# Key-side attention scores with the window mask folded into the pick operand, plus shared staging storage in the prepare phase

A Trainium2 kernel in raw Bass, reviewed for correctness before it was run.

## The reference

~~~python
import numpy as np
import jax
import jax.numpy as jnp
def _softmax(x, axis=-1):
    return jax.nn.softmax(x, axis=axis)
def _gelu(x):
    return jax.nn.gelu(x, approximate=True)
def _silu(x):
    return jax.nn.silu(x)
def _sigmoid(x):
    return jax.nn.sigmoid(x)
def _layernorm(x, axis=-1, eps=1e-05):
    m = jnp.mean(x, axis=axis, keepdims=True)
    v = jnp.var(x, axis=axis, keepdims=True)
    return (x - m) / jnp.sqrt(v + eps)
def _scatter_add(tgt, idx, src, axis=0):
    return tgt.at[idx].add(src)
def _segment_sum(src, seg, n):
    return jax.ops.segment_sum(src, seg, n)
kernel_name = 'mk_prb_d2_jaxref_r8_1c5917'
def setup_inputs(seed: int=0):
    np.random.seed(seed)
    _w = jnp.asarray
    def _L0_attn_setup():
        import jax, jax.numpy as jnp
        import numpy as np
        NUM_HEADS = 16
        WINDOW = 16
        key = jax.random.key(seed)
        kx, kq, kk, kv, ko = jax.random.split(key, 5)
        B, S, D = (2, 512, 128)
        scale = 1.0 / np.sqrt(D)
        x = jax.random.normal(kx, (B, S, D), dtype=jnp.float32)
        Wq = jax.random.normal(kq, (D, D), dtype=jnp.float32) * scale
        Wk = jax.random.normal(kk, (D, D), dtype=jnp.float32) * scale
        Wv = jax.random.normal(kv, (D, D), dtype=jnp.float32) * scale
        Wo = jax.random.normal(ko, (D, D), dtype=jnp.float32) * scale
        return {'x': x, 'Wq': Wq, 'Wk': Wk, 'Wv': Wv, 'Wo': Wo}
    _L0_attn_in = _L0_attn_setup()
    def _L0_ffn_setup():
        import jax, jax.numpy as jnp
        import numpy as np
        B, L, D = (4, 64, 128)
        E, TOP_K = (16, 4)
        F = 4 * D
        key = jax.random.key(seed)
        ks = jax.random.split(key, 6)
        scale = 0.02
        return {'x': jax.random.normal(ks[0], (B, L, D), jnp.float32), 'keys': jax.random.normal(ks[1], (E, D), jnp.float32), 'w1': jax.random.normal(ks[2], (E, F, D), jnp.float32) * scale, 'b1': jnp.zeros((E, F), jnp.float32), 'w2': jax.random.normal(ks[3], (E, D, F), jnp.float32) * scale, 'b2': jnp.zeros((E, D), jnp.float32), 'rw': jax.random.normal(ks[4], (E, D), jnp.float32) * scale, 'rb': jnp.zeros((E,), jnp.float32)}
    _L0_ffn_in = _L0_ffn_setup()
    def _L1_attn_setup():
        import jax, jax.numpy as jnp
        import numpy as np
        import math
        B, S, E, H = (2, 256, 128, 16)
        D = E // H
        WINDOW = 64
        EPS = 1e-05
        def _layernorm(x, gamma, beta):
            mu = jnp.mean(x, axis=-1, keepdims=True)
            var = jnp.var(x, axis=-1, keepdims=True)
            return (x - mu) * jax.lax.rsqrt(var + EPS) * gamma + beta
        key = jax.random.key(seed)
        ks = jax.random.split(key, 5)
        return {'x': jax.random.normal(ks[0], (B, S, E), jnp.float32), 'W_qkv': jax.random.normal(ks[1], (E, 3 * E), jnp.float32) * E ** (-0.5), 'b_qkv': jax.random.normal(ks[2], (3 * E,), jnp.float32) * 0.02, 'q_gamma': jnp.ones((D,), jnp.float32), 'q_beta': jnp.zeros((D,), jnp.float32), 'k_gamma': jnp.ones((D,), jnp.float32), 'k_beta': jnp.zeros((D,), jnp.float32), 'W_out': jax.random.normal(ks[3], (E, E), jnp.float32) * E ** (-0.5), 'b_out': jax.random.normal(ks[4], (E,), jnp.float32) * 0.02}
    _L1_attn_in = _L1_attn_setup()
    def _L1_ffn_setup():
        import jax, jax.numpy as jnp
        import numpy as np
        BLOCK = 16
        _GRID = jnp.array([0.0, 0.5, 1.0, 1.5, 2.0, 3.0, 4.0, 6.0], dtype=jnp.float32)
        _MID = jnp.array([0.25, 0.75, 1.25, 1.75, 2.5, 3.5, 5.0], dtype=jnp.float32)
        def fp4_quant_dequant(x):
            shape = x.shape
            xb = x.reshape(shape[:-1] + (shape[-1] // BLOCK, BLOCK))
            scale = jnp.max(jnp.abs(xb), axis=-1, keepdims=True) / 6.0
            scale = jnp.maximum(scale, jnp.float32(1e-12))
            xn = xb / scale
            idx = jnp.searchsorted(_MID, jnp.abs(xn))
            q = _GRID[idx] * jnp.sign(xn) * scale
            return q.reshape(shape)
        def fp4_linear(x, w):
            xq = fp4_quant_dequant(x)
            wq = fp4_quant_dequant(w)
            return jnp.einsum('bsk,nk->bsn', xq, wq)
        key = jax.random.key(seed)
        k1, k2, k3, k4 = jax.random.split(key, 4)
        H, I = (128, 352)
        x = jax.random.normal(k1, (4, 512, H), dtype=jnp.float32)
        w_gate = jax.random.normal(k2, (I, H), dtype=jnp.float32) * 0.02
        w_up = jax.random.normal(k3, (I, H), dtype=jnp.float32) * 0.02
        w_down = jax.random.normal(k4, (H, I), dtype=jnp.float32) * 0.02
        return {'x': x, 'w_gate': w_gate, 'w_up': w_up, 'w_down': w_down}
    _L1_ffn_in = _L1_ffn_setup()
    _d = {'L0_attn_x': _L0_attn_in['x'], 'L0_attn_Wq': _L0_attn_in['Wq'], 'L0_attn_Wk': _L0_attn_in['Wk'], 'L0_attn_Wv': _L0_attn_in['Wv'], 'L0_attn_Wo': _L0_attn_in['Wo'], 'L0_ffn_keys': _L0_ffn_in['keys'], 'L0_ffn_w1': _L0_ffn_in['w1'], 'L0_ffn_b1': _L0_ffn_in['b1'], 'L0_ffn_w2': _L0_ffn_in['w2'], 'L0_ffn_b2': _L0_ffn_in['b2'], 'L0_ffn_rw': _L0_ffn_in['rw'], 'L0_ffn_rb': _L0_ffn_in['rb'], 'L1_attn_W_qkv': _L1_attn_in['W_qkv'], 'L1_attn_b_qkv': _L1_attn_in['b_qkv'], 'L1_attn_q_gamma': _L1_attn_in['q_gamma'], 'L1_attn_q_beta': _L1_attn_in['q_beta'], 'L1_attn_k_gamma': _L1_attn_in['k_gamma'], 'L1_attn_k_beta': _L1_attn_in['k_beta'], 'L1_attn_W_out': _L1_attn_in['W_out'], 'L1_attn_b_out': _L1_attn_in['b_out'], 'L1_ffn_w_gate': _L1_ffn_in['w_gate'], 'L1_ffn_w_up': _L1_ffn_in['w_up'], 'L1_ffn_w_down': _L1_ffn_in['w_down']}
    _x0 = _d['L0_attn_x']
    _d['L0_attn_x'] = jax.random.normal(jax.random.fold_in(jax.random.key(seed), 1), (16, 256, 128), dtype=_x0.dtype)
    del _x0
    return _d
def reference(L0_attn_x, L0_attn_Wq, L0_attn_Wk, L0_attn_Wv, L0_attn_Wo, L0_ffn_keys, L0_ffn_w1, L0_ffn_b1, L0_ffn_w2, L0_ffn_b2, L0_ffn_rw, L0_ffn_rb, L1_attn_W_qkv, L1_attn_b_qkv, L1_attn_q_gamma, L1_attn_q_beta, L1_attn_k_gamma, L1_attn_k_beta, L1_attn_W_out, L1_attn_b_out, L1_ffn_w_gate, L1_ffn_w_up, L1_ffn_w_down):
    def _L0_attn_ref(x, Wq, Wk, Wv, Wo):
        import jax, jax.numpy as jnp
        import numpy as np
        NUM_HEADS = 16
        WINDOW = 16
        B, S, D = x.shape
        H, W = (NUM_HEADS, WINDOW)
        hd = D // H
        lp = W // 2
        rp = W - lp - 1
        q = (x @ Wq.T).reshape(B, S, H, hd)
        k = (x @ Wk.T).reshape(B, S, H, hd)
        v = (x @ Wv.T).reshape(B, S, H, hd)
        kp = jnp.pad(k, ((0, 0), (lp, rp), (0, 0), (0, 0)))
        vp = jnp.pad(v, ((0, 0), (lp, rp), (0, 0), (0, 0)))
        idx = jnp.arange(S)[:, None] + jnp.arange(W)[None, :]
        kw = kp[:, idx]
        vw = vp[:, idx]
        real_pos = idx - lp
        valid = (real_pos >= 0) & (real_pos < S)
        scores = jnp.einsum('bshd,bswhd->bhsw', q, kw) / jnp.sqrt(jnp.asarray(hd, x.dtype))
        scores = jnp.where(valid[None, None, :, :], scores, -jnp.inf)
        probs = jax.nn.softmax(scores, axis=-1)
        out = jnp.einsum('bhsw,bswhd->bshd', probs, vw).reshape(B, S, D)
        return out @ Wo.T
    def _L0_ffn_ref(x, keys, w1, b1, w2, b2, rw, rb):
        import jax, jax.numpy as jnp
        import numpy as np
        B, L, D = (4, 64, 128)
        E, TOP_K = (16, 4)
        F = 4 * D
        diff = x[:, :, None, :] - keys
        dist2 = jnp.sum(diff * diff, axis=-1)
        logits = -dist2 + jnp.einsum('bld,ed->ble', x, rw) + rb
        topv, topi = jax.lax.top_k(logits, TOP_K)
        w = jax.nn.softmax(topv, axis=-1)
        hidden = jax.nn.gelu(jnp.einsum('bld,efd->blef', x, w1) + b1, approximate=False)
        exp_out = jnp.einsum('blef,edf->bled', hidden, w2) + b2
        sel = jnp.take_along_axis(exp_out, topi[..., None], axis=2)
        fused = jnp.sum(w[..., None] * sel, axis=2)
        return fused
    def _L1_attn_ref(x, W_qkv, b_qkv, q_gamma, q_beta, k_gamma, k_beta, W_out, b_out):
        import jax, jax.numpy as jnp
        import numpy as np
        import math
        B, S, E, H = (2, 256, 128, 16)
        D = E // H
        WINDOW = 64
        EPS = 1e-05
        def _layernorm(x, gamma, beta):
            mu = jnp.mean(x, axis=-1, keepdims=True)
            var = jnp.var(x, axis=-1, keepdims=True)
            return (x - mu) * jax.lax.rsqrt(var + EPS) * gamma + beta
        b, s, e = x.shape
        qkv = (x @ W_qkv + b_qkv).reshape(b, s, 3, H, D).transpose(2, 0, 3, 1, 4)
        q, k, v = (qkv[0], qkv[1], qkv[2])
        q = _layernorm(q, q_gamma, q_beta)
        k = _layernorm(k, k_gamma, k_beta)
        scores = jnp.einsum('bhqd,bhkd->bhqk', q, k) / math.sqrt(D)
        row = jnp.arange(s)[:, None]
        col = jnp.arange(s)[None, :]
        masked = (col > row) | (row - col >= WINDOW)
        scores = jnp.where(masked[None, None], -jnp.inf, scores)
        attn = jax.nn.softmax(scores, axis=-1)
        out = jnp.einsum('bhqk,bhkd->bhqd', attn, v)
        out = out.transpose(0, 2, 1, 3).reshape(b, s, e)
        return out @ W_out + b_out
    def _L1_ffn_ref(x, w_gate, w_up, w_down):
        import jax, jax.numpy as jnp
        import numpy as np
        BLOCK = 16
        _GRID = jnp.array([0.0, 0.5, 1.0, 1.5, 2.0, 3.0, 4.0, 6.0], dtype=jnp.float32)
        _MID = jnp.array([0.25, 0.75, 1.25, 1.75, 2.5, 3.5, 5.0], dtype=jnp.float32)
        def fp4_quant_dequant(x):
            shape = x.shape
            xb = x.reshape(shape[:-1] + (shape[-1] // BLOCK, BLOCK))
            scale = jnp.max(jnp.abs(xb), axis=-1, keepdims=True) / 6.0
            scale = jnp.maximum(scale, jnp.float32(1e-12))
            xn = xb / scale
            idx = jnp.searchsorted(_MID, jnp.abs(xn))
            q = _GRID[idx] * jnp.sign(xn) * scale
            return q.reshape(shape)
        def fp4_linear(x, w):
            xq = fp4_quant_dequant(x)
            wq = fp4_quant_dequant(w)
            return jnp.einsum('bsk,nk->bsn', xq, wq)
        gate = fp4_linear(x, w_gate)
        y = fp4_linear(x, w_up)
        h = jax.nn.silu(gate) * y
        return fp4_linear(h, w_down)
    x = L0_attn_x
    xn = _layernorm(x, axis=-1)
    x = x + _L0_attn_ref(xn, L0_attn_Wq, L0_attn_Wk, L0_attn_Wv, L0_attn_Wo) + _L0_ffn_ref(xn, L0_ffn_keys, L0_ffn_w1, L0_ffn_b1, L0_ffn_w2, L0_ffn_b2, L0_ffn_rw, L0_ffn_rb)
    xn = _layernorm(x, axis=-1)
    x = x + _L1_attn_ref(xn, L1_attn_W_qkv, L1_attn_b_qkv, L1_attn_q_gamma, L1_attn_q_beta, L1_attn_k_gamma, L1_attn_k_beta, L1_attn_W_out, L1_attn_b_out) + _L1_ffn_ref(xn, L1_ffn_w_gate, L1_ffn_w_up, L1_ffn_w_down)
    return x
_drawn_inputs = setup_inputs
def setup_inputs(seed=0):
    import zlib
    import numpy as np
    out = dict(_drawn_inputs(seed))
    spreads = {'L0_ffn_b1': (0.0, 0.322),
     'L0_ffn_b2': (0.0, 0.1),
     'L0_ffn_rb': (0.0, 0.8),
     'L1_attn_q_gamma': (1.0, 0.6),
     'L1_attn_q_beta': (0.0, 0.632),
     'L1_attn_k_gamma': (1.0, 0.6),
     'L1_attn_k_beta': (0.0, 2.0)}
    factors = {'L0_ffn_rw': 8.0,
     'L1_attn_b_qkv': 8.075,
     'L1_attn_b_out': 8.96,
     'L1_ffn_w_gate': 6.309,
     'L1_ffn_w_up': 6.135,
     'L1_ffn_w_down': 6.182}
    for name, (base, spread) in spreads.items():
        noise = np.random.default_rng([zlib.crc32(name.encode()), seed]).standard_normal(out[name].shape)
        drawn = base * np.exp(spread * noise) if base else spread * noise
        out[name] = jnp.asarray(drawn.astype(out[name].dtype))
    for name, factor in factors.items():
        out[name] = (out[name] * factor).astype(out[name].dtype)
    return out
~~~

## The kernel before

This version passed the check below.

Parts that the change does not touch are left out, as marked.

~~~python
import concourse.bass as bass
from concourse import mybir
from concourse.alu_op_type import AluOpType as ALU
from contextlib import ExitStack, contextmanager
FP32 = mybir.dt.float32
BF16 = mybir.dt.bfloat16
I32 = mybir.dt.int32
U32 = mybir.dt.uint32
ACT = mybir.ActivationFunctionType
AX = mybir.AxisListType
P = 128
EPS = 1e-5
NEG = -1.0e30
ROUND = 12582912.0
AHEAD = 2
QW = 64
class Chain:
    def __init__(self, eng, sem, per_turn=0):
        self.eng, self.sem, self.per_turn, self.base, self.count = eng, sem, per_turn, 0, 0
    def turn(self, i):
        self.base, self.count = i * self.per_turn, 0
    def __call__(self, ins):
        self.count += 1
        ins.then_inc(self.sem, 1)
        self.eng.wait_ge(self.sem, AHEAD + self.base + self.count)
    def apart(self, ins, passed):
        self(ins)
# ... lines 28 to 31 left out
def phase(nc):
    held = []
    engines = (nc.vector, nc.scalar, nc.gpsimd, nc.tensor, nc.sync)
    def sem(name, ahead=True):
        held.append(nc.alloc_semaphore(name))
# ... lines 37 to 41 left out
    nc.all_engine_barrier()
def bc(ap, shape):
    return ap.to_broadcast(shape)
def build(nc, io, out):
    x_d = io["L0_attn_x"].rearrange("b s d -> (b s) d")
    out_d = out.rearrange("b s d -> (b s) d")
    B, S, D = io["L0_attn_x"].shape
    T = B * S
    NT = T // P
    E, F, _ = io["L0_ffn_w1"].shape
    FC = F // P
    TOP = 4
    NS = T * TOP // P + E
    H = 16
    HD = D // H
    ctx = ExitStack()
    with ctx:
        def sb(name, shape, dt=FP32):
            return ctx.enter_context(nc.sbuf_tensor(name, shape, dt))
        def sem(name):
            return nc.alloc_semaphore(name)
        slot_x = nc.dram_tensor("slot_x", ((NS + E) * P, D), FP32, kind="Internal").ap()
        slot_y = nc.dram_tensor("slot_y", (NS * P, D), FP32, kind="Internal").ap()
        X = sb("X", [P, NT, D])
        XN = sb("XN", [P, NT, D])
        XNT = sb("XNT", [P, T])
        ident = sb("ident", [P, P])
        identb = sb("identb", [P, P], BF16)
        PA = ctx.enter_context(nc.psum_tensor("banks", [P, 8, 512], FP32))
        PS = [PA[:, i] for i in range(8)]
        topw = sb("topw", [P, NT, TOP])
        slot = sb("slot", [P, NT, TOP], I32)
        gap = sb("gap", [P, E], I32)
        wins = (Window(-8, 7, [(0, 136), (120, 136)], [0, 32, 96, 128], [0, 1, 2, 3]),
                Window(-63, 0, [(0, 128), (64, 192)], [0, 64, 128], [0, 0, 1, 2]))
        pick = sb("pick", [P, H, P], BF16)
        consts = [AttentionConstants(sb, layer, wins[layer], pick, HD) for layer in range(2)]
        I = io["L1_ffn_w_gate"].shape[0]
        wT = sb("wT", [P, 2, I])
        dT = sb("dT", [P, -(-I // P), D])
        moe = ExitStack()
        with moe:
            def sbm(name, shape, dt=FP32):
                return moe.enter_context(nc.sbuf_tensor(name, shape, dt))
            w1T = sbm("w1T", [P, E, F])
            w2T = sbm("w2T", [P, E, FC * D])
# ... lines 88 to 91 left out
            attention(nc, 0, wins[0], consts[0], X, ident, identb, PA, B,
                      XNT=XNT, pool_side=lambda sb, sem: send_rows(nc, sb, sem, XN, slot, gap, slot_x, NT, TOP))
# ... lines 94 to 97 left out
def prepare(nc, io, wins, consts, wT, dT, x_d, X, XN, XNT, ident, identb, PS, topw, slot, gap, expert_of, w1T, w2T, b1T, b2bc, slot_x, NT, NS, E, TOP):
    D, F = P, io["L0_ffn_w1"].shape[1]
    FC = F // P
    G = 4
    NG = NT // G
    ZR = 4
    BEFORE = NG // 2 + 2
    with phase(nc) as new_sem, ExitStack() as c:
        sb = lambda n, s, d=FP32: c.enter_context(nc.sbuf_tensor(n, s, d))
        sem = new_sem
        keys = sb("keys", [E, D]); rw = sb("rw", [E, D]); rb = sb("rb", [E, 1]); route_w = sb("route_w", [E, D + 1])
        key_sq = sb("key_sq", [E, D]); key_n = sb("key_n", [E, 1])
        routeT = sb("routeT", [P, E]); bias_row = sb("bias_row", [1, G, E]); ones_row = sb("ones_row", [1, P])
        stats = sb("stats", [P, NT, 6]); mv = sb("mv", [P, NT, 2])
        std = sb("std", [P, NT, 1]); rstd = sb("rstd", [P, NT, 1]); eps = sb("eps", [P, 1])
        xn_st = [sb(f"xn_st{h}", [P, G, D]) for h in range(2)]
        xnT_st = [sb(f"xnT_st{h}", [P, G * P]) for h in range(2)]
        sq = [sb(f"sq{h}", [P, G, D]) for h in range(2)]; x_sq = [sb(f"x_sq{h}", [P, G, 1]) for h in range(2)]
        logits = sb("logits", [P, NT, E]); best = sb("best", [P, NT, 8]); besti = sb("besti", [P, NT, 8], U32)
        iota_i = sb("iota_i", [P, E], I32); iota_f = sb("iota_f", [P, E]); iota_j = sb("iota_j", [P, NS], I32)
        row_i, dump_i = sb("row_i", [P, E], I32), sb("dump_i", [P, E], I32)
        rowf, dumpf, gapf, gap_in, endf = (sb(n, [P, E]) for n in ("rowf", "dumpf", "gapf", "gap_in", "endf"))
        jf = sb("jf", [P, NS])
        bestf = sb("bestf", [P, NT, TOP]); hot = sb("hot", [P, NT, TOP, E]); hotb = sb("hotb", [P, NT, E], BF16)
        upper = sb("upper", [P, P]); upperb = sb("upperb", [P, P], BF16); onesb = sb("onesb", [P, P], BF16)
        rank = sb("rank", [P, NT, E]); runA = sb("runA", [P, NT, E]); runB = sb("runB", [P, NT, E])
        tot = sb("tot", [P, NT, E])
        te = sb("te", [P, E]); endA = sb("endA", [P, E]); endB = sb("endB", [P, E]); start = sb("start", [P, E])
        slotf = sb("slotf", [P, NT, TOP]); ge = sb("ge", [P, NS, E]); ef = sb("ef", [P, NS])
        wsum = sb("wsum", [P, NT, 1]); wexp = sb("wexp", [P, NT, TOP]); wd = sb("wd", [P, NT, TOP])
        w1_in = sb("w1_in", [P, 2, FC, D]); w2_in = sb("w2_in", [P, 2, F])
        zeros = sb("zeros", [P, D]); b1_in = sb("b1_in", [E * FC, P])
        a_in = [sb(f"a_in{n}", [P, D]) for n in range(4)]
        I = wT.shape[2]
        IC = -(-I // P)
        LASTC = I - (IC - 1) * P
        N1, N2 = 2 * IC * D // 16, I // 16
        g_in, d_in = sb("g_in", [P, 2, IC, D]), sb("d_in", [P, I])
        fq = [sb("fq_" + n, [P, N1 + N2]) for n in ("amax", "scale", "inv")]
        flat = ge[:].rearrange("p j e -> p (j e)")
        fq += [flat[:, n:n + (N1 + N2) * 16].rearrange("p (b s) -> p b s", s=16) for n in (0, (N1 + N2) * 16)]
        a_in_sem, a_turned, a_kept, mask_own, c_in = sem("a_in"), sem("a_turned"), sem("a_kept"), sem("mask_own"), sem("c_in")
        f_clear, f_in, f_own, f_ready, f_turned, f_kept = (sem("fw_" + n) for n in ("clear", "in", "own", "ready", "turned", "kept"))
        x_in = [sem(f"x_in{q}") for q in range(4)]
        r_in, r_pool, r_own, r_turned, r_kept = sem("r_in"), sem("r_pool"), sem("r_own"), sem("r_turned"), sem("r_kept")
        stats_own, mv_ready, std_ready, cen_own = sem("stats_own"), sem("mv_ready"), sem("std_ready"), sem("cen_own")
        xn_ready, xn_kept, xn_turned = sem("xn_ready"), sem("xn_kept"), sem("xn_turned")
        xnT_ready, xnT_kept, sq_ready, sq_own = sem("xnT_ready"), sem("xnT_kept"), sem("sq_ready"), sem("sq_own")
        logits_made, logits_kept = sem("logits_made"), sem("logits_kept")
        own = sem("route_own")
        hot_ready, counted, w_diff, w_exp = sem("hot_ready"), sem("counted"), sem("w_diff"), sem("w_exp")
# ... lines 149 to 156 left out
        def _(sp):
# ... lines 158 to 184 left out
            c1 = consts[1]
            sp.dma_start(c1.wqkv[:], io["L1_attn_W_qkv"]).then_inc(c_in, 16)
            sp.dma_start(c1.wout[:], io["L1_attn_W_out"]).then_inc(c_in, 16)
            sp.dma_start(c1.bias[:], io["L1_attn_b_qkv"].partition_broadcast(P)).then_inc(c_in, 16)
            sp.dma_start(c1.bout[:], io["L1_attn_b_out"].partition_broadcast(P)).then_inc(c_in, 16)
# ... lines 190 to 195 left out
        def _(pool):
            nc.gpsimd.memset(ident[:], 0.0).then_inc(ident_zero, 1)
            pool.wait_ge(ident_zero, AHEAD + 1)
            nc.gpsimd.affine_select(out=ident[:], in_=ident[:], compare_op=ALU.not_equal, fill=1.0, base=0,
                                    pattern=[[-1, P]], channel_multiplier=1).then_inc(ident_ready, 1)
            nc.gpsimd.iota(iota_i[:], pattern=[[1, E]], base=0, channel_multiplier=0).then_inc(r_pool, 1)
            nc.gpsimd.iota(iota_j[:], pattern=[[1, NS]], base=0, channel_multiplier=0).then_inc(r_pool, 1)
            nc.gpsimd.iota(row_i[:], pattern=[[0, E]], base=0, channel_multiplier=1).then_inc(r_pool, 1)
            nc.gpsimd.iota(dump_i[:], pattern=[[P, E]], base=NS * P, channel_multiplier=1).then_inc(r_pool, 1)
            nc.gpsimd.memset(upper[:], 1.0).then_inc(r_pool, 1)
            pool.wait_ge(r_pool, AHEAD + 5)
            nc.gpsimd.affine_select(out=upper[:], in_=upper[:], compare_op=ALU.is_gt, fill=0.0, base=0,
                                    pattern=[[1, P]], channel_multiplier=-1).then_inc(r_pool, 1)
            with pool.Fori(0, NG // 2) as i:
                for h in range(2):
                    g = i * 2 + h
                    pool.wait_ge(xn_ready, AHEAD + g + 1)
                    nc.gpsimd.tensor_copy(XN[:, bass.ds(g * G, G), :], xn_st[h][:]).then_inc(xn_kept, 1)
            n = 0
            for win, const in zip(wins, consts):
                for t in range(2):
                    first, cols = win.keys[t]
                    n = window_mask(nc, pool, const.maskA[t], cols, win, first, t * P, False, mask_own, n)
                for j in range(4):
                    n = window_mask(nc, pool, const.maskB[j], QW, win, win.starts[win.of[j]], j * QW, True, mask_own, n)
            pick = consts[0].pick
            H = pick.shape[1]
            nc.gpsimd.memset(pick[:], 0.0).then_inc(mask_own, 1)
            for part in range(2):
                pool.wait_ge(mask_own, AHEAD + n + 1 + part)
                nc.gpsimd.affine_select(out=pick[:], in_=pick[:], compare_op=ALU.not_equal, fill=1.0, base=-H * part,
                                        pattern=[[-1, H], [0, P]], channel_multiplier=1).then_inc(mask_own, 1)
            pool.wait_ge(mask_own, AHEAD + n + 3)
        @block.tensor
        def _(pe):
            pe.wait_ge(ident_ready, AHEAD + 1)
            pe.wait_ge(r_own, AHEAD + 4)
            nc.tensor.transpose(PS[2][:, 0:E], route_w[:, 0:D], ident[0:E, 0:E])
            nc.tensor.matmul(PS[2][0:1, 32:32 + E], key_n[:], ident[0:E, 0:E], start=True, stop=True).then_inc(r_turned, 1)
            pe.wait_ge(b_in, AHEAD + 32)
            nc.tensor.transpose(PS[3][:, 0:E * FC], b1_in[:], ident[0:E * FC, 0:E * FC]).then_inc(b1_turned, 1)
            pe.wait_ge(r_kept, AHEAD + 3)
# ... lines 238 to 268 left out
            pe.wait_ge(hot_ready, AHEAD + 1)
            pe.wait_ge(xnT_ready, AHEAD + NG)
            hb = hotb[:].rearrange("p t e -> p (t e)")
            nc.tensor.matmul(PS[0][:], upperb[:], hb, start=True, stop=True)
            nc.tensor.matmul(PS[1][:], onesb[:], hb, start=True, stop=True).then_inc(counted, 1)
            with pe.Fori(BEFORE, E // 2) as i:
                for h in range(2):
# ... lines 276 to 290 left out
        def _(act):
# ... lines 292 to 294 left out
            act.wait_ge(ident_ready, AHEAD + 1)
            nc.scalar.copy(identb[:], ident[:]).then_inc(identb_ready, 1)
            act.wait_ge(zero_ready, AHEAD + 1)
            rows, fills = P * ZR, 0
            for at in range((NS - E) * P, NS * P, rows):
                act.dma_start(slot_x[at:at + rows].rearrange("(p r) d -> p r d", p=P), bc(zeros[:].unsqueeze(1), [P, ZR, D])).then_inc(zero_stored, 16)
                fills += 1
            def keep_weights(e, h):
                act.wait_ge(w1_turned, AHEAD + e + 1)
                nc.scalar.copy(w1T[:, bass.ds(e, 1), :], PS[4 + h][:].rearrange("p (o f) -> p o f", o=1)).then_inc(w1_kept, 1)
                act.wait_ge(w2_turned, AHEAD + e + 1)
                nc.scalar.copy(w2T[:, bass.ds(e, 1), :], PS[6 + h][:].rearrange("p (o f) -> p o f", o=1)).then_inc(w2_kept, 1)
            with act.Fori(0, NG // 2) as i:
                for h in range(2):
                    g = i * 2 + h
                    act.wait_ge(xn_turned, AHEAD + g + 1)
                    act.wait_ge(xnT_kept, AHEAD + g - 1)
                    act.wait_ge(logits_made, AHEAD + g - 1)
                    nc.scalar.copy(xnT_st[h][:], PS[h][:]).then_inc(xnT_ready, 1)
                    act.wait_ge(logits_kept, AHEAD + g - 1)
                    nc.scalar.activation(sq[h][:], xn_st[h][:], ACT.Square).then_inc(sq_ready, 1)
                    act.wait_ge(xnT_ready, AHEAD + g + 1)
                    nc.scalar.copy(XNT[:, bass.ds(g * (G * P), G * P)], xnT_st[h][:]).then_inc(xnT_kept, 1)
                    keep_weights(g, h)
            with act.Fori(NG // 2, BEFORE) as i:
# ... lines 320 to 325 left out
                    keep_weights(i * 2 + h, h)
            act.wait_ge(a_turned, AHEAD + 1)
            nc.scalar.copy(consts[0].wqkv[:], PS[2][:, 0:3 * D]).then_inc(a_kept, 1)
            nc.scalar.copy(consts[0].wout[:], PS[2][:, 3 * D:4 * D]).then_inc(a_kept, 1)
            act.wait_ge(f_turned, AHEAD + 1)
            for n in range(2):
                nc.scalar.copy(wT[:, n], PS[3 + n][:, 0:I]).then_inc(f_kept, 1)
            nc.scalar.copy(dT[:, 0:IC - 1], PS[5][:, 0:(IC - 1) * P].rearrange("p (c d) -> p c d", d=D)).then_inc(f_kept, 1)
            nc.scalar.copy(dT[0:LASTC, IC - 1], PS[5][0:LASTC, (IC - 1) * P:IC * P]).then_inc(f_kept, 1)
            act.wait_ge(a_kept, AHEAD + 2)
            act.wait_ge(f_kept, AHEAD + 4)
            act.wait_ge(zero_stored, AHEAD + fills * 16)
            act.wait_ge(identb_ready, AHEAD + 1)
            act.wait_ge(w1_kept, AHEAD + E)
            act.wait_ge(w2_kept, AHEAD + E)
        @block.vector
        def _(dve):
            link = Chain(dve, own)
            nc.vector.memset(zeros[:], 0.0).then_inc(zero_ready, 1)
# ... lines 345 to 353 left out
            nc.vector.tensor_copy(routeT[:], PS[2][:, 0:E]).then_inc(r_kept, 1)
            nc.vector.tensor_copy(bias_row[:], bc(PS[2][0:1, 32:32 + E].unsqueeze(1), [1, G, E])).then_inc(r_kept, 1)
            nc.vector.memset(eps[:], EPS)
            nc.vector.memset(ones_row[:], 1.0).then_inc(r_kept, 1)
# ... lines 358 to 370 left out
            def normalize(g, h):
                dve.wait_ge(xn_kept, AHEAD + g - 1)
                dve.wait_ge(xn_turned, AHEAD + g - 1)
                dve.wait_ge(sq_ready, AHEAD + g - 1)
# ... lines 375 to 379 left out
            def keep_logits(g, h):
# ... lines 381 to 384 left out
                nc.vector.tensor_tensor(logits[:, bass.ds(g * G, G), :], PS[2 + h][:, 0:G * E].rearrange("p (t e) -> p t e", t=G),
                                        bc(x_sq[h][:], [P, G, E]), ALU.subtract).then_inc(logits_kept, 1)
            normalize(0, 0)
            with dve.Fori(0, NG // 2 - 1) as i:
# ... lines 389 to 393 left out
            keep_logits(NG - 1, 1)
            dve.wait_ge(logits_kept, AHEAD + NG)
            for t in range(NT):
                last = nc.vector.max(best[:, t], logits[:, t])
# ... lines 398 to 402 left out
            dve.wait_ge(r_pool, AHEAD + 6)
            nc.vector.tensor_copy(upperb[:], upper[:])
            nc.vector.memset(onesb[:], 1.0)
            nc.vector.tensor_copy(jf[:], iota_j[:])
            nc.vector.tensor_copy(rowf[:], row_i[:])
            nc.vector.tensor_copy(dumpf[:], dump_i[:])
            link(nc.vector.tensor_copy(iota_f[:], iota_i[:]))
            link(nc.vector.tensor_tensor(wd[:], best[:, :, 0:TOP], bc(best[:, :, 0:1], [P, NT, TOP]), ALU.subtract))
            dve.sem_inc(w_diff, 1)
            for k in range(TOP):
                last = nc.vector.tensor_tensor(hot[:, :, k, :], bc(bestf[:, :, k:k + 1], [P, NT, E]),
                                               bc(iota_f[:].unsqueeze(1), [P, NT, E]), ALU.is_equal)
            link(last)
            link(nc.vector.tensor_tensor(runA[:], hot[:, :, 0, :], hot[:, :, 1, :], ALU.add))
            link(nc.vector.tensor_tensor(runA[:], runA[:], hot[:, :, 2, :], ALU.add))
            nc.vector.tensor_tensor(hotb[:], runA[:], hot[:, :, 3, :], ALU.add).then_inc(hot_ready, 1)
            dve.wait_ge(f_in, AHEAD + 80)
            gv, dv = g_in[:].rearrange("p n c (b s) -> p (n c b) s", s=16), d_in[:].rearrange("p (b s) -> p b s", s=16)
            quantize(nc, Chain(dve, f_own), [(v, v, [w[:, at] for w in fq], f_ready)
# ... lines 422 to 462 left out
            link(nc.vector.tensor_copy(expert_of[:], ef[:]))
            dve.wait_ge(w_exp, AHEAD + 1)
            link(nc.vector.tensor_reduce(wsum[:], wexp[:], AX.X, ALU.add))
            link(nc.vector.reciprocal(wsum[:], wsum[:]))
            link(nc.vector.tensor_tensor(topw[:], wexp[:], bc(wsum[:], [P, NT, TOP]), ALU.mult))
class Window:
    def __init__(self, lo, hi, keys, starts, of):
        self.lo, self.hi, self.keys, self.starts, self.of = lo, hi, keys, starts, of
class AttentionConstants:
    def __init__(self, sb, layer, win, pick, HD):
        D, pre = P, f"c{layer}_"
        self.wqkv, self.wout = sb(pre + "wqkv", [P, 3 * D]), sb(pre + "wout", [P, D])
        self.maskA = [sb(pre + f"maskA{t}", [P, win.keys[t][1]], BF16) for t in range(2)]
        self.maskB = [sb(pre + f"maskB{j}", [P, QW], BF16) for j in range(4)]
        self.pick = pick
        if layer == 1:
            self.bias, self.bout = sb(pre + "bias", [P, 3 * D]), sb(pre + "bout", [P, D])
            self.gamma, self.beta = sb(pre + "gamma", [P, 2, HD]), sb(pre + "beta", [P, 2, HD])
def window_mask(nc, pool, mask, cols, win, first_key, first_query, keys_on_partitions, own, count):
    m = mask[:, 0:cols]
    nc.gpsimd.memset(m, 0.0).then_inc(own, 1)
    cm, step = (1, -1) if keys_on_partitions else (-1, 1)
    base = first_key - first_query
    pool.wait_ge(own, AHEAD + count + 1)
    nc.gpsimd.affine_select(out=m, in_=m, compare_op=ALU.is_ge, fill=NEG, base=base - win.lo, pattern=[[step, cols]],
                            channel_multiplier=cm).then_inc(own, 1)
    pool.wait_ge(own, AHEAD + count + 2)
    nc.gpsimd.affine_select(out=m, in_=m, compare_op=ALU.is_ge, fill=NEG, base=win.hi - base, pattern=[[-step, cols]],
                            channel_multiplier=-cm).then_inc(own, 1)
    return count + 3
def attention(nc, layer, win, const, X, ident, identb, PA, NB, XNT=None, pool_side=None, gathered=None):
    D, H, HD, SLOTS = P, 16, 8, 8
    NW = len(win.starts)
    SCALE = float(HD) ** -0.5
    Q1, Q2, Q3 = (0, 1, 3), (3, 1, 2), 5
    K1, K2, K3 = (1, 2, 3), (2, 2, 2), 0
    pre = f"a{layer}_"
    with phase(nc) as new_sem, ExitStack() as c:
        sb = lambda n, s, d=FP32: c.enter_context(nc.sbuf_tensor(pre + n, s, d))
        sem = lambda n, ahead=True: new_sem(pre + n, ahead)
        wqkv, wout, maskA, maskB, pick = const.wqkv, const.wout, const.maskA, const.maskB, const.pick
        if layer == 1:
            bias, gamma, beta, bout = const.bias, const.gamma, const.beta, const.bout
        xb = [sb(f"xb{p}", [P, 2 * P]) for p in range(2)]
        qk = sb("qk", [P, 2, 2, D])
        qst, kst = (sb(n, [P, 2 * H, SLOTS, HD], BF16) for n in ("qst", "kst"))
        rest = sb("rest", [P, 2, 2 * H, HD])
        QT = [sb(f"QT{p}", [P, 8, 2 * P], BF16) for p in range(2)]
        KT = [sb(f"KT{p}", [P, 8, 2 * P], BF16) for p in range(2)]
        V = [sb(f"V{p}", [P, NW, H, HD + 1]) for p in range(2)]
# ... lines 513 to 515 left out
        PT = [sb(f"PT{j}", [P, H, QW]) for j in range(2)]
# ... lines 517 to 534 left out
            pool_program = pool_side(sb, sem)
        xb_ready, qk_made, qk_kept, v_made, v_kept = (sem(n) for n in ("xb_ready", "qk_made", "qk_kept", "v_made", "v_kept"))
        p1_ready, r1_ready, p2_ready, st_ready = (sem(n) for n in ("p1_ready", "r1_ready", "p2_ready", "st_ready"))
        stack_turned, stack_kept = sem("stack_turned"), sem("stack_kept")
        score_made, max_done, m_ready, m_turned, m_kept = (sem(n) for n in ("score_made", "max_done", "m_ready", "m_turned", "m_kept"))
        key_made, exp_done, pv_made = sem("key_made"), sem("exp_done"), sem("pv_made")
        att_ready, att_turned, attT_ready, proj_made, added = (sem(n) for n in ("att_ready", "att_turned", "attT_ready", "proj_made", "added"))
        front_own, m_own, norm_own, clear, add_own = sem("front_own"), sem("m_own"), sem("norm_own"), sem("clear"), sem("add_own")
        QKB, QB, KB, TB = 0, 2, 4, 6
        CLEARED = 6 + layer
        turn_bank = (TB, QKB, TB, TB)
        turnb = [PA[:, n].bitcast(BF16) for n in turn_bank]
        mTp = PA[:, TB, 0:64].bitcast(BF16)
        OB = (1, 7)
        O = [PA[:, n, 0:2 * H * (HD + 1)].rearrange("p (t h d) -> p t h d", t=2, h=H) for n in OB]
        attTp, proj = [PA[:, n, 0:2 * P] for n in OB], [PA[:, n, 2 * D:4 * D] for n in OB]
        nc.all_engine_barrier()
        block = c.enter_context(nc.Block())
        def parts(stack, where):
# ... lines 554 to 569 left out
        def _(pe):
# ... lines 571 to 613 left out
            def turn_max(x, t):
                wait(pe, m_ready, 2 * x + t + 1)
                nc.tensor.transpose(mTp, mst[t][:], identb[:]).then_inc(m_turned, 1)
            def key_scores(x, p, s):
                j, par = s // 2, s % 2
                w0, at = win.starts[win.of[j]], slice(64 * par, 64 * par + 64)
                wait(pe, m_kept, 2 * x + j // 2 + 1)
                wait(pe, exp_done, 8 * x + s - 1)
                bank = PA[:, KB + par].rearrange("p (i q) -> p i q", i=8)
                nc.tensor.matmul(bank, identb[:], bc(maskB[j][:].unsqueeze(1), [P, 8, QW]), start=True, stop=False,
                                 skip_group_check=True)
                for i in range(8):
                    nc.tensor.matmul(bank[:, i], pick[:, 2 * i + par], mT[p][j // 2][:, (j % 2) * QW:(j % 2 + 1) * QW],
                                     start=False, stop=False, skip_group_check=True)
                for i in range(8):
                    last = nc.tensor.matmul(bank[:, i], KT[p][at, i, w0:w0 + P], QT[p][at, i, j * QW:(j + 1) * QW],
                                            start=False, stop=(i == 7), skip_group_check=True)
                last.then_inc(key_made, 1)
            def head_sums(x, p, s):
                j, par = s // 2, s % 2
                wait(pe, exp_done, 8 * x + s + 1)
                if s == 0:
                    wait(pe, v_kept, x + 1)
# ... lines 637 to 711 left out
        def _(act):
            src = (qk[:] if layer == 0 else cen[:].rearrange("p (w t h) d -> p w t (h d)", w=2, t=2)
                   ).rearrange("p w t (h d) -> p w (t h) d", h=H)
            def part1(x):
                wait(act, qk_kept if layer == 0 else qn_ready, x + 1)
                wait(act, stack_turned, 4 * x)
                nc.scalar.copy(parts(qst, Q1), bc(src[:, 0].unsqueeze(2), [P, 2 * H, Q1[2], HD]))
                nc.scalar.copy(parts(kst, K1), bc(src[:, 1].unsqueeze(2), [P, 2 * H, K1[2], HD])).then_inc(p1_ready, 1)
            def part2(x):
                wait(act, r1_ready, x + 1)
                nc.scalar.copy(parts(qst, Q2), bc(rest[:, 0].unsqueeze(2), [P, 2 * H, Q2[2], HD]))
                nc.scalar.copy(parts(kst, K2), bc(rest[:, 1].unsqueeze(2), [P, 2 * H, K2[2], HD])).then_inc(p2_ready, 1)
            def exponentials(x, s):
                j, par = s // 2, s % 2
# ... lines 726 to 729 left out
            def keep(x, p, n):
# ... lines 731 to 734 left out
                wait(act, max_done, 8 * (x - 1))
                nc.scalar.copy(dst[p][:, :, t * P:(t + 1) * P], turnb[n].rearrange("p (i q) -> p i q", i=8)).then_inc(stack_kept, 1)
            def keep_max(x, p, t):
                wait(act, m_turned, 2 * x + t + 1)
                nc.scalar.copy(mT[p][t][:], mTp).then_inc(m_kept, 1)
            def iteration(b, p, has):
                q = 1 - p
                for s in range(8):
# ... lines 743 to 748 left out
                    if s == 0 and has(2) and layer == 0:
                        wait(act, qk_made, b + 3)
                        wait(act, r1_ready, b + 2)
                        nc.scalar.copy(qk[:].rearrange("p w t d -> p (w t d)"), PA[:, QKB]).then_inc(qk_kept, 1)
                    if s == 2:
                        if has(2) and layer == 1:
# ... lines 755 to 760 left out
                    if s == 3:
                        if has(-1):
                            wait(act, att_turned, b)
                            nc.scalar.copy(attT[:], attTp[q]).then_inc(attT_ready, 1)
                        if has(1) and layer == 0:
                            wait(act, v_made, b + 2)
                            wait(act, pv_made, 8 * b)
                            nc.scalar.copy(V[q][:, :, :, 0:HD].rearrange("p w h d -> p (w h) d"),
                                           PA[:, QKB, 0:NW * D].rearrange("p (w d) -> p w d", d=HD)).then_inc(v_kept, 1)
                    if s == 4:
                        if has(3) and layer == 1:
                            wait(act, xn_turned, b + 4)
                            wait(act, v_made, b + 2)
                            nc.scalar.copy(xb[q][:], PA[:, TB, 0:2 * P]).then_inc(xb_ready, 1)
                    if s == 5 and has(2):
                        if layer == 1:
# ... lines 777 to 784 left out
                    if s == 7 and has(2):
                        keep(b + 2, p, 0)
                        keep(b + 2, p, 1)
            act.wait_ge(clear, AHEAD + CLEARED)
            iterations(act, iteration)
        @block.vector
        def _(dve):
            PER, DEV, TOK = 7, 10, 2 * TOP - 1 + 3 if layer == 1 else 0
# ... lines 793 to 838 left out
            def normalize(x):
                wait(dve, xn_kept, x)
                wait(dve, xn_turned, x)
                xt = halves(x)
# ... lines 843 to 855 left out
            def subtract_mean(x):
                heads = qk[:].rearrange("p w t (h d) -> p (w t h) d", h=H)
                wait(dve, p1_ready, x)
                nc.vector.tensor_tensor(cen[:], heads, bc(mean[:], [P, 4 * H, HD]), ALU.subtract).then_inc(cen_ready, 1)
            def variance(x):
                own.base, own.count = x * PER, 2
# ... lines 862 to 895 left out
            def maximum(x, n):
# ... lines 897 to 899 left out
                nc.vector.tensor_reduce(mx[t][:, 4 * r:4 * r + 4].rearrange("p (i par) -> p par i", par=2),
                                        PA[:, QB:QB + 2, 0:2 * nk].rearrange("p b (i k) -> p b i k", i=2),
                                        AX.X, ALU.max).then_inc(max_done, 1)
            def less_max(x, t):
                wait(dve, max_done, 8 * x + 4 * t + 4)
# ... lines 905 to 909 left out
            def over_sums(x, p):
# ... lines 911 to 913 left out
                nc.vector.tensor_tensor(att[:].rearrange("p t (h d) -> p t h d", h=H), O[p][:, :, :, 0:HD],
                                        bc(rden[:], [P, 2, H, HD]), ALU.mult).then_inc(att_ready, 1)
            def add(x, p):
                xt = X[:, bass.ds(2 * x, 2), :].rearrange("p t d -> p (t d)")
# ... lines 918 to 925 left out
            def iteration(b, p, has):
                q = 1 - p
                for s in range(8):
# ... lines 929 to 980 left out
                    if s == 7:
                        if has(2):
                            keep(b + 2, p, 0)
                            keep(b + 2, p, 1)
                        if has(4) and layer == 1:
                            statistics(b + 4)
            nc.vector.memset(qst[:], 0.0).then_inc(clear, 1)
            nc.vector.memset(kst[:], 0.0).then_inc(clear, 1)
            for t in range(2):
                nc.vector.memset(mst[t][:], 0.0).then_inc(clear, 1)
                nc.vector.memset(V[t][:, :, :, HD:HD + 1], 1.0).then_inc(clear, 1)
            if layer == 1:
                nc.vector.memset(var[:], 1.0).then_inc(clear, 1)
            dve.wait_ge(clear, AHEAD + CLEARED)
            iterations(dve, iteration)
            dve.wait_ge(added, AHEAD + NB)
            if layer == 1:
                bown = Chain(dve, add_own)
                bown(nc.vector.tensor_tensor(X[:], X[:], bc(bout[:].unsqueeze(1), [P, 2 * NB, D]), ALU.add))
        @block.gpsimd
        def _(pool):
            if pool_side is not None:
                pool_program(pool)
                return
            def gather(b, p):
                pool.wait_ge(summed, AHEAD + b - 1)
                nc.gpsimd.tensor_copy(idx[p][:], slot[:, bass.ds(2 * b, 2), :].rearrange("p t k -> p (t k)")
                                      ).then_inc(idx_ready, 1)
                pool.wait_ge(idx_ready, AHEAD + b + 1)
                pool.sem_inc(passed, 1)
                for t in range(2):
# ... lines 1012 to 1017 left out
            def keep_norm(b):
                pool.wait_ge(xn_ready, AHEAD + b + 1)
                nc.gpsimd.tensor_copy(XN[:, bass.ds(2 * b, 2), :], xn[:]).then_inc(xn_kept, 1)
            gather(0, 0)
            gather(1, 1)
# ... lines 1023 to 1026 left out
            for p in range(2):
                keep_norm(NB - 2 + p)
            pool.wait_ge(xn_kept, AHEAD + NB)
def send_rows(nc, sb, sem, XN, slot, gap, slot_x, NT, TOP):
    E = gap.shape[1]
# ... lines 1032 to 1036 left out
    sent = [sem(f"sent{h}", False) for h in range(2)]
    def program(pool):
        def send(i, h):
            t = i * 2 + h
            if not isinstance(i, int):
                pool.wait_ge(sent[h], i * (16 * TOP))
            nc.gpsimd.tensor_copy(idx[h][:], slot[:, bass.ds(t, 1), :].rearrange("p o k -> p (o k)")
                                  ).then_inc(idx_ready, 1)
            nc.gpsimd.tensor_copy(row[h][:], XN[:, bass.ds(t, 1), :].rearrange("p o d -> p (o d)")
                                  ).then_inc(row_ready, 1)
            pool.wait_ge(idx_ready, AHEAD + t + 1)
            pool.wait_ge(row_ready, AHEAD + t + 1)
            pool.sem_inc(passed, 1)
            for k in range(TOP):
                nc.gpsimd.indirect_dma_start(
                    out=slot_x, out_offset=bass.IndirectOffsetOnAxis(ap=idx[h][:, k:k + 1].bitcast(U32), axis=0),
                    in_=row[h][:], in_offset=None).then_inc(sent[h], 16)
        nc.gpsimd.memset(zero_row[:], 0.0).then_inc(zero_ready, 1)
        pool.wait_ge(zero_ready, AHEAD + 1)
        pool.sem_inc(passed, 1)
        for e in range(E):
# ... lines 1058 to 1062 left out
        with pool.Fori(1, NT // 2) as i:
            for h in range(2):
                send(i, h)
        pool.wait_ge(zero_sent, 16 * E)
        for h in range(2):
            pool.wait_ge(sent[h], (NT // 2) * 16 * TOP)
    return program
def experts(nc, XN, slot, expert_of, slot_x, slot_y, w1T, w2T, b1T, b2bc, ident, PS, NT, NS, E, FC, TOP):
    D = P
    with phase(nc) as new_sem, ExitStack() as c:
        sb = lambda n, s, d=FP32: c.enter_context(nc.sbuf_tensor(n, s, d))
        sem = lambda n, ahead=True: new_sem("e_" + n, ahead)
        G = 4
        NR = 2 * G
        xin = sb("xin", [P, NR, D])
        xT = sb("xT", [P, 2, P])
        NWB = 4
# ... lines 1080 to 1158 left out
        def _(act):
            def keep_x(j, r):
                h = r % 2
                act.wait_ge(x_turned, AHEAD + j + 1)
                act.wait_ge(up_made, AHEAD + j - 1)
                nc.scalar.copy(xT[:, h], tx[h][:, 0:P]).then_inc(xT_ready, 1)
            def step(j, r, left):
                h = r % 2
# ... lines 1167 to 1239 left out
QUANTIZE_OWN = 9
def ffn(nc, wT, dT, X, XN, out_d, ident, PA, NT):
    D = P
    I = wT.shape[2]
    IC = -(-I // P)
    LASTC = I - (IC - 1) * P
    with phase(nc) as new_sem, ExitStack() as c:
        sb = lambda n, s, d=FP32: c.enter_context(nc.sbuf_tensor("f_" + n, s, d))
# ... lines 1248 to 1262 left out
        ND = NT // 2
# ... lines 1264 to 1370 left out
_INS = ['L0_attn_x', 'L0_attn_Wq', 'L0_attn_Wk', 'L0_attn_Wv', 'L0_attn_Wo', 'L0_ffn_keys', 'L0_ffn_w1', 'L0_ffn_b1',
# ... lines 1372 to 1374 left out
def kernel(**inputs):
# ... lines 1376 to 1380 left out
    for name in _INS:
        a = np.ascontiguousarray(inputs[name])
        arrays[f"in_{name}"] = a
        io[name] = nc.dram_tensor(f"in_{name}", a.shape, mybir.dt.from_np(a.dtype), kind="ExternalInput").ap()
    shape = arrays["in_L0_attn_x"].shape
    out = nc.dram_tensor("out", shape, FP32, kind="ExternalOutput").ap()
# ... lines 1387 to 1390 left out
~~~

## The change

The key-side score pass used to run a separate identity matmul that laid the window mask over the whole bank before the per-head max and the K·Q products were added. The change puts a sliding band mask in rows 64 to 127 of `pick` and a one-hot query code in columns 64 to 127 of `mst`. One matmul per head then delivers both the max and the mask, and `c0` picks the right slice of the band. To pay for the larger `pick` tables, `hot` shares one `area` with the normalisation staging buffers, guarded by two added waits.

~~~diff
--- before.py
+++ after.py
@@ -73,10 +73,9 @@
         slot = sb("slot", [P, NT, TOP], I32)
         gap = sb("gap", [P, E], I32)
         wins = (Window(-8, 7, [(0, 136), (120, 136)], [0, 32, 96, 128], [0, 1, 2, 3]),
                 Window(-63, 0, [(0, 128), (64, 192)], [0, 64, 128], [0, 0, 1, 2]))
-        pick = sb("pick", [P, H, P], BF16)
-        consts = [AttentionConstants(sb, layer, wins[layer], pick, HD) for layer in range(2)]
+        consts = [AttentionConstants(sb, layer, wins[layer], H, HD) for layer in range(2)]
         I = io["L1_ffn_w_gate"].shape[0]
         wT = sb("wT", [P, 2, I])
         dT = sb("dT", [P, -(-I // P), D])
         moe = ExitStack()
@@ -109,17 +108,19 @@
         key_sq = sb("key_sq", [E, D]); key_n = sb("key_n", [E, 1])
         routeT = sb("routeT", [P, E]); bias_row = sb("bias_row", [1, G, E]); ones_row = sb("ones_row", [1, P])
         stats = sb("stats", [P, NT, 6]); mv = sb("mv", [P, NT, 2])
         std = sb("std", [P, NT, 1]); rstd = sb("rstd", [P, NT, 1]); eps = sb("eps", [P, 1])
-        xn_st = [sb(f"xn_st{h}", [P, G, D]) for h in range(2)]
-        xnT_st = [sb(f"xnT_st{h}", [P, G * P]) for h in range(2)]
+        area = sb("area", [P, max(4 * G * D, NT * TOP * E)])
+        xn_st = [area[:, h * G * D:(h + 1) * G * D].rearrange("p (t d) -> p t d", t=G) for h in range(2)]
+        xnT_st = [area[:, (2 + h) * G * D:(3 + h) * G * D] for h in range(2)]
+        hot = area[:, 0:NT * TOP * E].rearrange("p (t k e) -> p t k e", t=NT, k=TOP)
         sq = [sb(f"sq{h}", [P, G, D]) for h in range(2)]; x_sq = [sb(f"x_sq{h}", [P, G, 1]) for h in range(2)]
         logits = sb("logits", [P, NT, E]); best = sb("best", [P, NT, 8]); besti = sb("besti", [P, NT, 8], U32)
         iota_i = sb("iota_i", [P, E], I32); iota_f = sb("iota_f", [P, E]); iota_j = sb("iota_j", [P, NS], I32)
         row_i, dump_i = sb("row_i", [P, E], I32), sb("dump_i", [P, E], I32)
         rowf, dumpf, gapf, gap_in, endf = (sb(n, [P, E]) for n in ("rowf", "dumpf", "gapf", "gap_in", "endf"))
         jf = sb("jf", [P, NS])
-        bestf = sb("bestf", [P, NT, TOP]); hot = sb("hot", [P, NT, TOP, E]); hotb = sb("hotb", [P, NT, E], BF16)
+        bestf = sb("bestf", [P, NT, TOP]); hotb = sb("hotb", [P, NT, E], BF16)
         upper = sb("upper", [P, P]); upperb = sb("upperb", [P, P], BF16); onesb = sb("onesb", [P, P], BF16)
         rank = sb("rank", [P, NT, E]); runA = sb("runA", [P, NT, E]); runB = sb("runB", [P, NT, E])
         tot = sb("tot", [P, NT, E])
         te = sb("te", [P, E]); endA = sb("endA", [P, E]); endB = sb("endB", [P, E]); start = sb("start", [P, E])
@@ -135,8 +136,9 @@
         g_in, d_in = sb("g_in", [P, 2, IC, D]), sb("d_in", [P, I])
         fq = [sb("fq_" + n, [P, N1 + N2]) for n in ("amax", "scale", "inv")]
         flat = ge[:].rearrange("p j e -> p (j e)")
         fq += [flat[:, n:n + (N1 + N2) * 16].rearrange("p (b s) -> p b s", s=16) for n in (0, (N1 + N2) * 16)]
+        pick_made, pick_kept = sem("pick_made"), sem("pick_kept")
         a_in_sem, a_turned, a_kept, mask_own, c_in = sem("a_in"), sem("a_turned"), sem("a_kept"), sem("mask_own"), sem("c_in")
         f_clear, f_in, f_own, f_ready, f_turned, f_kept = (sem("fw_" + n) for n in ("clear", "in", "own", "ready", "turned", "kept"))
         x_in = [sem(f"x_in{q}") for q in range(4)]
         r_in, r_pool, r_own, r_turned, r_kept = sem("r_in"), sem("r_pool"), sem("r_own"), sem("r_turned"), sem("r_kept")
@@ -215,18 +217,20 @@
             for win, const in zip(wins, consts):
                 for t in range(2):
                     first, cols = win.keys[t]
                     n = window_mask(nc, pool, const.maskA[t], cols, win, first, t * P, False, mask_own, n)
-                for j in range(4):
-                    n = window_mask(nc, pool, const.maskB[j], QW, win, win.starts[win.of[j]], j * QW, True, mask_own, n)
-            pick = consts[0].pick
-            H = pick.shape[1]
-            nc.gpsimd.memset(pick[:], 0.0).then_inc(mask_own, 1)
-            for part in range(2):
-                pool.wait_ge(mask_own, AHEAD + n + 1 + part)
-                nc.gpsimd.affine_select(out=pick[:], in_=pick[:], compare_op=ALU.not_equal, fill=1.0, base=-H * part,
-                                        pattern=[[-1, H], [0, P]], channel_multiplier=1).then_inc(mask_own, 1)
-            pool.wait_ge(mask_own, AHEAD + n + 3)
+                n = window_mask(nc, pool, const.band, QW + P, win, 0, 0, False, mask_own, n)
+            for const in consts:
+                pick = const.pick
+                H = pick.shape[1]
+                nc.gpsimd.memset(pick[:], 0.0).then_inc(mask_own, 1)
+                for part in range(2):
+                    pool.wait_ge(mask_own, AHEAD + n + 1 + part)
+                    nc.gpsimd.affine_select(out=pick[:], in_=pick[:], compare_op=ALU.not_equal, fill=1.0, base=-H * part,
+                                            pattern=[[-1, H], [0, QW + P]], channel_multiplier=1).then_inc(mask_own, 1)
+                n += 3
+                pool.wait_ge(mask_own, AHEAD + n)
+                pool.sem_inc(pick_made, 1)
         @block.tensor
         def _(pe):
             pe.wait_ge(ident_ready, AHEAD + 1)
             pe.wait_ge(r_own, AHEAD + 4)
@@ -331,8 +335,13 @@
             for n in range(2):
                 nc.scalar.copy(wT[:, n], PS[3 + n][:, 0:I]).then_inc(f_kept, 1)
             nc.scalar.copy(dT[:, 0:IC - 1], PS[5][:, 0:(IC - 1) * P].rearrange("p (c d) -> p c d", d=D)).then_inc(f_kept, 1)
             nc.scalar.copy(dT[0:LASTC, IC - 1], PS[5][0:LASTC, (IC - 1) * P:IC * P]).then_inc(f_kept, 1)
+            for n, const in enumerate(consts):
+                H = const.pick.shape[1]
+                act.wait_ge(pick_made, AHEAD + n + 1)
+                nc.scalar.copy(const.pick[QW:P], bc(const.band[QW:P].unsqueeze(1), [P - QW, H, QW + P])).then_inc(pick_kept, 1)
+            act.wait_ge(pick_kept, AHEAD + 2)
             act.wait_ge(a_kept, AHEAD + 2)
             act.wait_ge(f_kept, AHEAD + 4)
             act.wait_ge(zero_stored, AHEAD + fills * 16)
             act.wait_ge(identb_ready, AHEAD + 1)
@@ -408,8 +417,10 @@
             nc.vector.tensor_copy(dumpf[:], dump_i[:])
             link(nc.vector.tensor_copy(iota_f[:], iota_i[:]))
             link(nc.vector.tensor_tensor(wd[:], best[:, :, 0:TOP], bc(best[:, :, 0:1], [P, NT, TOP]), ALU.subtract))
             dve.sem_inc(w_diff, 1)
+            dve.wait_ge(xn_kept, AHEAD + NG)
+            dve.wait_ge(xnT_kept, AHEAD + NG)
             for k in range(TOP):
                 last = nc.vector.tensor_tensor(hot[:, :, k, :], bc(bestf[:, :, k:k + 1], [P, NT, E]),
                                                bc(iota_f[:].unsqueeze(1), [P, NT, E]), ALU.is_equal)
             link(last)
@@ -468,14 +479,14 @@
 class Window:
     def __init__(self, lo, hi, keys, starts, of):
         self.lo, self.hi, self.keys, self.starts, self.of = lo, hi, keys, starts, of
 class AttentionConstants:
-    def __init__(self, sb, layer, win, pick, HD):
+    def __init__(self, sb, layer, win, H, HD):
         D, pre = P, f"c{layer}_"
         self.wqkv, self.wout = sb(pre + "wqkv", [P, 3 * D]), sb(pre + "wout", [P, D])
         self.maskA = [sb(pre + f"maskA{t}", [P, win.keys[t][1]], BF16) for t in range(2)]
-        self.maskB = [sb(pre + f"maskB{j}", [P, QW], BF16) for j in range(4)]
-        self.pick = pick
+        self.pick = sb(pre + "pick", [P, H, QW + P], BF16)
+        self.band = sb(pre + "band", [P, QW + P], BF16)
         if layer == 1:
             self.bias, self.bout = sb(pre + "bias", [P, 3 * D]), sb(pre + "bout", [P, D])
             self.gamma, self.beta = sb(pre + "gamma", [P, 2, HD]), sb(pre + "beta", [P, 2, HD])
 def window_mask(nc, pool, mask, cols, win, first_key, first_query, keys_on_partitions, own, count):
@@ -499,9 +510,9 @@
     pre = f"a{layer}_"
     with phase(nc) as new_sem, ExitStack() as c:
         sb = lambda n, s, d=FP32: c.enter_context(nc.sbuf_tensor(pre + n, s, d))
         sem = lambda n, ahead=True: new_sem(pre + n, ahead)
-        wqkv, wout, maskA, maskB, pick = const.wqkv, const.wout, const.maskA, const.maskB, const.pick
+        wqkv, wout, maskA, pick = const.wqkv, const.wout, const.maskA, const.pick
         if layer == 1:
             bias, gamma, beta, bout = const.bias, const.gamma, const.beta, const.bout
         xb = [sb(f"xb{p}", [P, 2 * P]) for p in range(2)]
         qk = sb("qk", [P, 2, 2, D])
@@ -540,9 +551,9 @@
         key_made, exp_done, pv_made = sem("key_made"), sem("exp_done"), sem("pv_made")
         att_ready, att_turned, attT_ready, proj_made, added = (sem(n) for n in ("att_ready", "att_turned", "attT_ready", "proj_made", "added"))
         front_own, m_own, norm_own, clear, add_own = sem("front_own"), sem("m_own"), sem("norm_own"), sem("clear"), sem("add_own")
         QKB, QB, KB, TB = 0, 2, 4, 6
-        CLEARED = 6 + layer
+        CLEARED = 8 + layer
         turn_bank = (TB, QKB, TB, TB)
         turnb = [PA[:, n].bitcast(BF16) for n in turn_bank]
         mTp = PA[:, TB, 0:64].bitcast(BF16)
         OB = (1, 7)
@@ -619,13 +630,12 @@
                 w0, at = win.starts[win.of[j]], slice(64 * par, 64 * par + 64)
                 wait(pe, m_kept, 2 * x + j // 2 + 1)
                 wait(pe, exp_done, 8 * x + s - 1)
                 bank = PA[:, KB + par].rearrange("p (i q) -> p i q", i=8)
-                nc.tensor.matmul(bank, identb[:], bc(maskB[j][:].unsqueeze(1), [P, 8, QW]), start=True, stop=False,
-                                 skip_group_check=True)
+                c0 = w0 - j * QW + QW
                 for i in range(8):
-                    nc.tensor.matmul(bank[:, i], pick[:, 2 * i + par], mT[p][j // 2][:, (j % 2) * QW:(j % 2 + 1) * QW],
-                                     start=False, stop=False, skip_group_check=True)
+                    nc.tensor.matmul(bank[:, i], pick[:, 2 * i + par, c0:c0 + P], mT[p][j // 2][:, (j % 2) * QW:(j % 2 + 1) * QW],
+                                     start=True, stop=False, skip_group_check=True)
                 for i in range(8):
                     last = nc.tensor.matmul(bank[:, i], KT[p][at, i, w0:w0 + P], QT[p][at, i, j * QW:(j + 1) * QW],
                                             start=False, stop=(i == 7), skip_group_check=True)
                 last.then_inc(key_made, 1)
@@ -986,9 +996,10 @@
                             statistics(b + 4)
             nc.vector.memset(qst[:], 0.0).then_inc(clear, 1)
             nc.vector.memset(kst[:], 0.0).then_inc(clear, 1)
             for t in range(2):
-                nc.vector.memset(mst[t][:], 0.0).then_inc(clear, 1)
+                nc.vector.memset(mst[t][:, 0:QW], 0.0).then_inc(clear, 1)
+                nc.vector.tensor_tensor(mst[t][:, QW:P], identb[:, 0:QW], identb[:, QW:P], ALU.add).then_inc(clear, 1)
                 nc.vector.memset(V[t][:, :, :, HD:HD + 1], 1.0).then_inc(clear, 1)
             if layer == 1:
                 nc.vector.memset(var[:], 1.0).then_inc(clear, 1)
             dve.wait_ge(clear, AHEAD + CLEARED)
~~~

## The check

The check is the build for the chip, then a run in the instruction-level simulator with its race detector on. The run must end, and the outputs must be finite and agree with the reference within bounds. The ways it can end:

A. it passes
B. a data race: two accesses to the same memory (SBUF, PSUM or DRAM) that nothing orders, a PSUM bank conflict among them
C. a semaphore race: a wait that different increments can meet, or an increment or clear that is not ordered with a wait and can change what the wait sees
D. deadlock or hang: instructions wait on each other for ever, whether the build finds the cycle, the simulator stops, or the run times out
E. NaN or inf turns up in an output or on the way
F. wrong values: finite, but they differ from the reference by more than the check allows
G. a read of memory that was never written or still holds another tile's data, or an access out of bounds
H. the build refuses the kernel: no space, an operand or instruction that the hardware rules do not allow, or a check of the builder such as low-precision accumulation
I. the chip stops the program with an error

## The review, before the run

**PSUM accumulation in `key_scores` (least trust).** `bank = PA[:, KB + par].rearrange("p (i q) -> p i q", i=8)` is 8 × 64 fp32 columns, exactly one 2 KiB bank.
- The old code opened the bank once, with the mask matmul at `start=True` over all 512 columns. Everything after it used `start=False`.
- The new code issues eight pick matmuls, each `start=True` on its own 64 columns. Only then does it issue eight K·Q matmuls with `start=False`.
- The Trainium skill's PSUM page says a starting matmul clears the written-bits of the whole bank in every quadrant it writes, while leaving the data alone. The output here has 128 partitions, so all four quadrants are cleared.
- After pick `i=0`, bits are set on columns 0–63. Pick `i=1` clears those and sets 64–127, and so on. After pick `i=7`, only columns 448–511 are marked.
- K·Q for `i=0..6` therefore finds clear bits and overwrites the pick result. Only `i=7` adds to it.
- Seven of the eight heads of each parity, 14 of 16 in all, lose both max and mask. `skip_group_check=True` removes the simulator's objection.

Losing the max cancels in the softmax, but losing the mask does not. Layer 0 would weigh all 128 keys of the block instead of 16, and layer 1 would see future keys. Unshifted scores from normalised q and k should stay well below fp32 exp overflow, so the damage is finite. `start=(i == 0)`, or pairing each pick with its K·Q matmul, would be sound.

**Mask geometry: safe.** `band[64+q, c]` is open when lo ≤ c − 64 − q ≤ hi. With `c0 = w0 - j * QW + QW`, this equals key minus query. Layer 0 gives c0 = 64, 32, 32, 0, and layer 1 gives 64, 0, 0, 0. So `c0 + P` never exceeds 192.

**One-hot half: safe.** `identb[:, 0:QW] + identb[:, QW:P]` gives 1 where p mod 64 equals c. After the transpose, row 64+c selects query c in either half of `mT`. Pick rows 0–31 carry the two head parts, rows 32–63 are zero, and the max should occupy only the low columns of `mst`.

**`mask_own` counts: safe.** Each window has two `maskA` tiles and one band, 9 increments, so n = 18. Each pick adds one memset and two selects, and the wait is for 21, then 24.

**Handover of `pick`: safe.** Pool raises `pick_made` only after `pool.wait_ge(mask_own, AHEAD + n)`, which also covers both bands. ACT waits for `AHEAD + n + 1`, overwrites rows 64–127, then waits for `pick_kept` at `AHEAD + 2`. The phase ends in a barrier before attention reads.

**`CLEARED`: safe.** Two stack memsets plus three operations for each of two `t` give 8, plus `var` in layer 1.

**`area` reuse: safe.** All four staging views fill 2048 floats, and `hot` is 32·4·16 = 2048.
- Pool reads are closed by `dve.wait_ge(xn_kept, AHEAD + NG)`.
- ACT copies are closed by `dve.wait_ge(xnT_kept, AHEAD + NG)`. That also follows `xn_turned`, so the PE transposes are covered.
- The PE logits reads and the ACT square must finish before the final `keep_logits`, whose results DVE awaits with `logits_kept`.

**Deadlock: none found.** Both awaited counters reach NG = 8 in the first ACT and Pool loops, which need nothing from `hot`. The `pick_made` producer does not depend on ACT's tail.

**Space: likely fine.** Persistent storage grows by 7936 bytes per partition (two 6144-byte picks and two 384-byte bands, less 4096 and 1024). The prepare phase saves 8192. Attention carries the growth without that saving, but its visible buffers look smaller.

**Legality: safe.** The slice at partition 64, the bf16 add and the bf16 matmuls are ordinary forms.

Chances: A 13%, B 3%, C 1%, D 1%, E 5%, F 73%, G 1%, H 3%, I 0%.

Forecast: F

## The result

The version gave wrong values.

~~~text
output 0 (16, 256, 128): relative error 4.635e-01 (under 2e-2 is asked for); farthest at (0, 79, 81): 6.441064834594727 for -6.309714317321777
~~~

## The repair

A later version passed the same check. Against the failing version:

~~~diff
--- before.py
+++ after.py
@@ -629,21 +629,20 @@
                 j, par = s // 2, s % 2
                 w0, at = win.starts[win.of[j]], slice(64 * par, 64 * par + 64)
                 wait(pe, m_kept, 2 * x + j // 2 + 1)
                 wait(pe, exp_done, 8 * x + s - 1)
                 bank = PA[:, KB + par].rearrange("p (i q) -> p i q", i=8)
                 c0 = w0 - j * QW + QW
                 for i in range(8):
                     nc.tensor.matmul(bank[:, i], pick[:, 2 * i + par, c0:c0 + P], mT[p][j // 2][:, (j % 2) * QW:(j % 2 + 1) * QW],
                                      start=True, stop=False, skip_group_check=True)
-                for i in range(8):
                     last = nc.tensor.matmul(bank[:, i], KT[p][at, i, w0:w0 + P], QT[p][at, i, j * QW:(j + 1) * QW],
-                                            start=False, stop=(i == 7), skip_group_check=True)
+                                            start=False, stop=True, skip_group_check=True)
                 last.then_inc(key_made, 1)
             def head_sums(x, p, s):
                 j, par = s // 2, s % 2
                 wait(pe, exp_done, 8 * x + s + 1)
                 if s == 0:
                     wait(pe, v_kept, x + 1)
                     wait(pe, added, x - 1)
                 for i in range(8):
                     h = 2 * i + par
~~~

## Why

**The fault.** It lies in the order and flags of the matmuls in `key_scores`. For one step `s`, the eight head tiles `bank[:, i]` are 64 fp32 columns each and share one bank, `PA[:, KB + par]`. The failing version first runs a loop of eight pick matmuls, each with `start=True`. A second loop then runs eight K·Q matmuls with `start=False`.

By the PSUM page of the Trainium skill, a starting matmul clears the written-bits of the whole 2 KiB bank in the quadrants it writes. The clearing keeps the bytes; the matmul then overwrites its own columns and sets bits only there. A matmul without the flag adds where the bit is set and overwrites where it is clear. Each output here has 128 rows, so all four quadrants take part.

Counting the two loops out:

- Pick `i=0` marks columns 0–63. Pick `i=1` clears that mark and sets 64–127, and so on.
- After pick `i=7`, only columns 448–511 are marked, though all 512 columns hold pick results.
- K·Q for `i=0` to `i=6` meets clear bits and replaces the pick result. K·Q for `i=7` adds.

The same happens for `par` 0 and 1, so 14 of the 16 heads lose what the pick matmul brought.

**From there to the message.** After this change the pick matmul carries the max term and the window mask together. The max term is the same for all keys of one query and head, so its loss cancels in the softmax. The mask's loss does not. In layer 0 those heads weigh all 128 keys of a block, where the window has 16. In layer 1 they also see keys later than the query. The results stay finite, which fits a relative error of 4.635e-01 and no NaN report.

The earlier version avoided this by opening the bank once, with the mask matmul over all 512 columns at `start=True`, and using `start=False` for everything after it.

**The repair.** It deletes the second `for i in range(8):`, so each K·Q matmul directly follows its own pick matmul. When K·Q `i` runs, its columns are marked and it adds. The next pick's start clears that mark, but tile `i` is already complete and its bytes stay. This is a cure, not a silenced check: `skip_group_check=True` stands before and after, and the values now agree.

The change from `stop=(i == 7)` to `stop=True` should not be what cures it (it was not run alone); the same page says the last-matmul flag has no observable effect on hardware. `last.then_inc(key_made, 1)` still sits on the final matmul. The band, `pick`, `mst`, `area`, `CLEARED` and the semaphores are unchanged by the repair, so they are not the cause.

Setting `start=(i == 0)` on the picks and keeping two loops should also work by the same rule (not run).

**Not settled.** No intermediate scores are shown. How much of the error comes from each layer, and how the element at (0, 79, 81) came to 6.44 for -6.31, cannot be read off.

## On a chip

Yes. The Trainium skill's PSUM page reports, as measured on trn2, that a second group's start makes the first group's next matmul overwrite its partial sum, with no error raised, so the chip would also silently drop the mask for these heads. No run on a chip is shown.

## The review in hindsight

The review named the cause and the letter. What decided it was counting the bits tile by tile, down to "only columns 448–511 are marked", instead of reading each `start=True` as private to its 64 columns. Noticing that the mask now travels in the overwritten operand then showed why the loss reaches the output, since a lost max alone would cancel. One of the two remedies it offered, "pairing each pick with its K·Q matmul", is the repair.

One step was thinner than it reads. "Unshifted scores from normalised q and k should stay well below fp32 exp overflow" was not worked out. In layer 0 only x is normalised, and q and k are plain projections of it. In layer 1 the scores also carry gamma and a key beta with spread 2.0. The choice of F over E rested on that estimate, and the finite result bears it out.

## What to carry to other kernels

When a change removes the one matmul that opened a whole PSUM bank and gives `start=True` to several narrower ones, list the written-bits after each matmul across the full bank and every quadrant written. Check whether each group sharing a bank and quadrant finishes before the next one starts. Where groups are interleaved under a single start flag, check that the flagged matmul is the first into that bank, that it covers every quadrant the groups write, and that the groups use disjoint columns. Treat `skip_group_check=True` as a sign that this count has to be done by hand.
